# A change to a kernel

A Trainium2 kernel in Tile for eight cores. Each change is traced through the code before it is run; then its result is given, and at the end why.

## The inputs

From the reference program:

~~~python
kernel_name = 'mk_hybrid_d1_jaxref_r8_85569f'
~~~

The reference program's inputs, by name, type and shape, before any split over the cores:

~~~text
L0_attn_a_hidden_states: bfloat16 [2, 1024, 512]
L0_attn_a_Wq: bfloat16 [512, 512]
L0_attn_a_Wc: bfloat16 [512, 64]
L0_attn_a_Wk: bfloat16 [64, 512]
L0_attn_a_Wv: bfloat16 [64, 512]
L0_attn_a_Wo: bfloat16 [512, 512]
L0_attn_b_w_attn: bfloat16 [512, 1536]
L0_attn_b_b_attn: bfloat16 [1536]
L0_attn_b_w_proj: bfloat16 [512, 512]
L0_attn_b_b_proj: bfloat16 [512]
L0_ffn_lora_A: bfloat16 [8, 16, 512]
L0_ffn_lora_B: bfloat16 [8, 512, 16]
L0_ffn_W: bfloat16 [512, 512]
L0_ffn_bias: bfloat16 [512]
L0_ffn_lora_weights: bfloat16 [8]
~~~

## The kernel

This version passes the check below.

~~~python
import math
import ml_dtypes
import numpy as np
import concourse.bass as bass
import concourse.tile as tile
from concourse import mybir
from concourse.libnrt import PhysicalAddress, get_dma_mask_from_physical, logical_to_physical_core_id
BF = mybir.dt.bfloat16
F32 = mybir.dt.float32
HF = mybir.dt.float16
ALU = mybir.AluOpType
ACTF = mybir.ActivationFunctionType
POOL = mybir.EngineType.Pool
NODE = 128
EPS = 1e-5
CHUNKS = [(0, 4), (4, 2), (6, 2)]
SHIFT_A = 60.0
SHIFT_B = 50.0
RATE = 2.0
AHEAD = 4
LAG = 4
def input_shard_spec():
    return {}
def _phys(lg, par):
    return logical_to_physical_core_id(lg, par, trn_type="TRN2")
def _engines(ps, dsts, per):
    taken, out = 0, []
    for pd in dsts:
        free = get_dma_mask_from_physical(ps, pd) & ~taken
        mine = [e for e in range(16) if free >> e & 1][:per]
        assert len(mine) == per, (ps, pd, hex(free))
        m = sum(1 << e for e in mine)
        taken |= m
        out.append(m)
    return out
def _bf(a):
    return np.asarray(a, np.float32).astype(ml_dtypes.bfloat16)
def _tables():
    pos = np.arange(1024, dtype=np.float32)
    inv = (1.0 / np.float32(10000.0) ** (np.arange(0, 16, 2, dtype=np.float32) / np.float32(16))).astype(np.float32)
    fr = inv[:, None] * pos[None, :]
    cos16 = np.cos(np.concatenate([fr, fr], 0)).astype(np.float32)
    sin16 = np.sin(np.concatenate([fr, fr], 0)).astype(np.float32)
    sin16[:8] *= -1.0
    cos = np.tile(cos16, (8, 1))
    sin = np.tile(sin16, (8, 1))
    base = np.float32(2 ** (-2 ** (-(math.log2(32) - 3))))
    slopes = (base ** np.arange(1, 33, dtype=np.float32)).astype(np.float32)
    s16 = slopes * np.float32(16)
    s1 = _bf(s16).astype(np.float32)
    s2 = _bf(s16 - s1).astype(np.float32)
    ph, pl = np.floor(pos / 32) * 32, pos % 32
    qrow = np.stack([np.ones_like(pos)] * 3 + [ph, pl, ph, pl, np.zeros_like(pos)])
    krow = np.zeros((4, 8, 8, 1024), np.float32)
    for g in range(4):
        for i in range(8):
            h = 8 * g + i
            t = (s1[h].astype(np.float64) + s2[h].astype(np.float64)) * pos
            for j in range(3):
                krow[g, j, i] = _bf(t).astype(np.float32)
                t = t - krow[g, j, i]
            krow[g, 3:5, i] = -s1[h]
            krow[g, 5:7, i] = -s2[h]
    hm = np.zeros((128, 8), np.float32)
    for h in range(8):
        hm[16 * h:16 * h + 16, h] = 1.0
    return cos.astype(np.float16), sin.astype(np.float16), _bf(qrow), _bf(krow), _bf(np.eye(128)), hm
class Kern:
    def __init__(self, tc, ins, outs):
        self.tc, self.nc, self.ins, self.out = tc, tc.nc, ins, outs[0]
        self.i = {k.replace("L0_", ""): v for k, v in ins.items()}
    def sb(self, shape, dt, name):
        return self.pool.tile(shape, dt, name=name)
    def ms(self, shape, dt):
        return self.psum.tile(shape, dt, name="ms", tag="ms", bufs=2)
    def load(self):
        nc, I = self.nc, self.i
        cos, sin, qrow, krow, ident, hm = _tables()
        t = {n: nc.inline_tensor(a, name="tb_" + n) for n, a in
             dict(cos=cos, sin=sin, qrow=qrow, krow=krow, ident=ident, hm=hm).items()}
        sb = self.sb
        S, A = nc.sync, nc.scalar
        self.xt = sb([128, 8, 512], BF, "xt")
        self.id_t = sb([128, 128], BF, "ident")
        self.hm = sb([128, 8], F32, "hm")
        self.wq = sb([128, 4, 128], BF, "wq")
        self.wqr = sb([128, 4, 8, 2, 8], BF, "wqr")
        self.wc = sb([128, 4, 128], BF, "wc")
        self.wk = sb([128, 128], BF, "wk")
        self.wkr = sb([128, 8, 2, 8], BF, "wkr")
        self.wv = sb([128, 128], BF, "wv")
        self.cos = sb([128, 1024], HF, "cos")
        self.sin = sb([128, 1024], HF, "sin")
        self.ident = self.id_t[:]
        for w in (self.wc, self.wk, self.wv):
            nc.vector.memset(w[:], 0.0)
        for grp in range(2):
            lo = 64 * (1 - grp)
            nc.gpsimd.memset(self.qb[lo:lo + 64, grp, :], 0.0)
            nc.gpsimd.memset(self.kzb[lo:lo + 64, 4 * grp:4 * grp + 4, :].rearrange("p a c -> p (a c)"), 0.0)
        A.dma_start(out=self.id_t[:], in_=t["ident"][:, :])
        A.dma_start(out=self.wc[:, :, 0:64], in_=I["attn_a_Wc"][:, :].rearrange("(k p) c -> p k c", p=128))
        A.dma_start(out=self.cos[:], in_=t["cos"][:, :])
        A.dma_start(out=self.sin[:], in_=t["sin"][:, :])
        A.dma_start(out=self.hm[:], in_=t["hm"][:, :])
        pid = S.partition_id()
        g, b = pid % 4, pid // 4
        xr = I["attn_a_hidden_states"][:, :, :].rearrange("b (t p) d -> p (b t) d", p=128)
        cols = bass.ds(g * 128, 128)
        for i in range(2):
            S.dma_start(out=self.xt[:, 2 * i:2 * i + 2, :], in_=xr[:, bass.ds(b * 8 + 2 * i, 2), :])
        S.dma_start(out=self.wk[0:64, :], in_=I["attn_a_Wk"][:, cols])
        S.dma_start(out=self.wq[:], in_=I["attn_a_Wq"][:, cols].rearrange("(k p) c -> p k c", p=128))
        S.dma_start(out=self.wv[0:64, :], in_=I["attn_a_Wv"][:, cols])
        for i in range(2, 4):
            S.dma_start(out=self.xt[:, 2 * i:2 * i + 2, :], in_=xr[:, bass.ds(b * 8 + 2 * i, 2), :])
        self.xo = sb([128, 2, 512], BF, "xo")
        self.wo = sb([128, 4, 512], BF, "wo")
        self.wp = sb([128, 4, 512], BF, "wp")
        self.w = sb([128, 4, 512], BF, "w")
        self.la = sb([128, 512], BF, "la")
        self.lb = sb([128, 4, 8, 16], BF, "lb")
        self.lw = sb([128, 1], BF, "lw")
        self.br = sb([128, 2, 512], BF, "br")
        self.wat = sb([128, 4, 3, 128], BF, "wat")
        self.bqk = sb([128, 2], BF, "bqk")
        self.bv = sb([128, 128], BF, "bv")
        S.dma_start(out=self.w[:], in_=I["ffn_W"][:, :].rearrange("(o p) d -> p o d", p=128))
        S.dma_start(out=self.la[:], in_=I["ffn_lora_A"][:, :, :].rearrange("n r d -> (n r) d"))
        for o in range(4):
            S.dma_start(out=self.lb[:, o], in_=I["ffn_lora_B"][:, 128 * o:128 * o + 128, :].rearrange("n p r -> p n r"))
        for n in range(8):
            S.dma_start(out=self.lw[16 * n:16 * n + 16, :],
                        in_=I["ffn_lora_weights"][n:n + 1].rearrange("(a b) -> a b", b=1).broadcast_to([16, 1]))
        for s in range(2):
            S.dma_start(out=self.xo[:, s:s + 1, :], in_=xr[:, bass.ds(b * 8 + 4 * s + g, 1), :])
        S.dma_start(out=self.wo[:], in_=I["attn_a_Wo"][:, :].rearrange("(k p) c -> p k c", p=128))
        S.dma_start(out=self.br[:, 0, :], in_=I["ffn_bias"][:].rearrange("(a d) -> a d", a=1).broadcast_to([128, 512]))
        S.dma_start(out=self.br[:, 1, :], in_=I["attn_b_b_proj"][:].rearrange("(a d) -> a d", a=1).broadcast_to([128, 512]))
        war = I["attn_b_w_attn"][:, :].rearrange("(k p) (s c) -> p k s c", p=128, s=3)
        for s in (1, 0, 2):
            S.dma_start(out=self.wat[:, :, s, :], in_=war[:, :, s, cols])
        ba = I["attn_b_b_attn"][:].rearrange("(s c o) -> s c o", s=3, o=1)
        for s in range(2):
            S.dma_start(out=self.bqk[:, s:s + 1], in_=ba[s, cols, :])
        S.dma_start(out=self.bv[:], in_=I["attn_b_b_attn"][:].rearrange("(s a c) -> s a c", s=3, a=1)[2, :, cols].broadcast_to([128, 128]))
        for grp in range(2):
            lo = 64 * (1 - grp)
            S.dma_start(out=self.qb[lo:lo + 8, grp, :], in_=t["qrow"][:, :])
            S.dma_start(out=self.kzb[lo:lo + 8, 4 * grp:4 * grp + 4, :],
                        in_=t["krow"][bass.ds(g, 1), :, 4 * grp:4 * grp + 4, :].rearrange("o p a c -> (o p) a c"))
        S.dma_start(out=self.wp[:], in_=I["attn_b_w_proj"][:, :].rearrange("(k p) c -> p k c", p=128))
    def clear(self):
        G = self.nc.gpsimd
        G.memset(self.va[:].rearrange("p a b c -> p (a b) c")[:, :, 16:17], 1.0)
        G.memset(self.vb[:].rearrange("p a b c -> p (a b) c")[:, :, 16:17], 1.0)
        for f in self.fin:
            G.memset(f[:].rearrange("p a b c -> p (a b c)"), 0.0)
    def transpose_out(self, xn, dst, eng, dt=BF):
        nc = self.nc
        ps = self.ms([128, 4, 128], dt)
        ident = self.ident if dt == BF else self.ident_h[:]
        for k in range(4):
            nc.tensor.transpose(ps[:, k, :], xn[:, 128 * k:128 * k + 128], ident)
        if eng == "act":
            nc.scalar.copy(out=dst, in_=ps[:])
        else:
            nc.vector.tensor_copy(out=dst, in_=ps[:])
    def ln_pre(self, h):
        nc = self.nc
        st = self.wk_pool.tile([128, 4, 6], F32, name="st", tag="st")
        mv = self.wk_pool.tile([128, 4, 2], F32, name="mv", tag="mv")
        rs = self.wk_pool.tile([128, 4], F32, name="rs", tag="rs")
        for half in range(2):
            for j in (2 * half, 2 * half + 1):
                nc.vector.bn_stats(out=st[:, j, :], in_=self.xt[:, 4 * h + j, :])
                nc.vector.bn_aggr(out=mv[:, j, :], in_=st[:, j, :])
            sl = slice(2 * half, 2 * half + 2)
            if h == 0:
                nc.scalar.activation(out=rs[:, sl], in_=mv[:, sl, 1], func=ACTF.Ln, bias=self.eps[:])
                nc.scalar.activation(out=rs[:, sl], in_=rs[:, sl], func=ACTF.Exp, scale=-0.5)
            else:
                nc.vector.tensor_scalar(out=rs[:, sl], in0=mv[:, sl, 1], scalar1=EPS, scalar2=None, op0=ALU.add)
                nc.gpsimd.tensor_tensor(out=rs[:, sl], in0=rs[:, sl], in1=self.mhalf[:].broadcast_to([128, 2]), op=ALU.pow)
            yield 1.6
        xn = {}
        for j in range(5):
            if j < 4:
                xn[j] = self.wk_pool.tile([128, 512], HF, name="xn", tag="xn", bufs=3)
                nc.vector.tensor_scalar(out=xn[j][:], in0=self.xt[:, 4 * h + j, :], scalar1=mv[:, j, 0:1], scalar2=rs[:, j:j + 1],
                                        op0=ALU.subtract, op1=ALU.mult)
            if j > 0:
                t = 4 * h + j - 1
                self.transpose_out(xn[j - 1], self.lnT[:, :, 128 * t:128 * t + 128], "act" if h == 0 and j % 2 else "dve", HF)
            yield 0.9
    def evac(self, out, in_, h):
        if h == 0:
            self.nc.scalar.copy(out=out, in_=in_)
        else:
            self.nc.vector.tensor_copy(out=out, in_=in_)
    def lat(self, h):
        nc = self.nc
        ps = self.ms([128, 512], F32)
        for k in range(4):
            nc.tensor.matmul(ps[:], lhsT=self.wc[:, k, :], rhs=self.lnT[:, k, 512 * h:512 * h + 512], start=k == 0, stop=k == 3)
            if k < 3:
                yield 0
        self.evac(self.latT[:, 512 * h:512 * h + 512], ps[:], h)
        yield 1.0
    def rope(self, get, dst, h, eng=None):
        nc = self.nc
        sl = slice(512 * h, 512 * h + 512)
        t = []
        for v, tab in enumerate((self.cos, self.sin)):
            ps = self.ms([128, 512], F32)
            for _ in get(v, ps):
                yield 0
            x = self.wk_pool.tile([128, 512], F32, name=f"t{v}", tag=f"t{v}")
            nc.vector.tensor_tensor(out=x[:], in0=ps[:], in1=tab[:, sl], op=ALU.mult)
            t.append(x)
            yield 0.3
        (eng or nc.vector).tensor_tensor(out=dst, in0=t[0][:], in1=t[1][:], op=ALU.add)
    def q_a(self, h):
        nc = self.nc
        def get(v, ps):
            for k in range(4):
                w = self.wq[:, k, :] if v == 0 else self.wqr[:, k].rearrange("p a b c -> p (a b c)")
                nc.tensor.matmul(ps[:], lhsT=w, rhs=self.lnT[:, k, 512 * h:512 * h + 512], start=k == 0, stop=k == 3)
                if k < 3:
                    yield
        yield from self.rope(get, self.qa[:, 512 * h:512 * h + 512], h)
        self.done.add(("q", h))
    def k_a(self, h):
        nc = self.nc
        def get(v, ps):
            w = self.wk[:] if v == 0 else self.wkr[:].rearrange("p a b c -> p (a b c)")
            nc.tensor.matmul(ps[:], lhsT=w, rhs=self.latT[:, 512 * h:512 * h + 512], start=True, stop=True)
            return ()
        kc = self.wk_pool.tile([128, 512], HF, name="kc", tag="kc", bufs=2)
        yield from self.rope(get, kc[:], h, nc.gpsimd if h == 0 else None)
        self.kc_a[h] = kc
    def kz_a(self, h, hs):
        for i in hs:
            self.done.add(("k", h, i))
            self.nc.vector.tensor_scalar(out=self.kza[:, i, 512 * h:512 * h + 512], in0=self.kc_a[h][:], scalar1=self.hm[:, i:i + 1],
                                         scalar2=None, op0=ALU.mult)
    def v_a(self, h):
        nc = self.nc
        ps = self.ms([128, 4, 128], F32)
        for j in range(4):
            t = 4 * h + j
            nc.tensor.matmul(ps[:, j, :], lhsT=self.latT[:, 128 * t:128 * t + 128], rhs=self.wv[:], start=True, stop=True)
        self.evac(self.va[:, 4 * h:4 * h + 4, :, 0:16], ps[:].rearrange("p t (h d) -> p t h d", h=8), h)
        self.done.add(("v", h))
        yield 0.5
    def prep_early(self):
        nc = self.nc
        self.ident_h = self.sb([128, 128], HF, "identh")
        nc.scalar.copy(out=self.ident_h[:], in_=self.ident)
        for half in range(2):
            nc.gpsimd.tensor_copy(out=self.wkr[:, :, half, :],
                                  in_=self.wk[:].rearrange("p (h s d) -> p h s d", h=8, s=2)[:, :, 1 - half, :])
        for half in range(2):
            nc.gpsimd.tensor_copy(out=self.wqr[:, :, :, half, :],
                                  in_=self.wq[:].rearrange("p k (h s d) -> p k h s d", h=8, s=2)[:, :, :, 1 - half, :])
    def prep_lora(self):
        nc = self.nc
        self.lbT = self.sb([128, 512], BF, "lbT")
        self.weff = self.sb([128, 4, 512], BF, "weff")
        lw32 = self.sb([128, 1], F32, "lw32")
        nc.vector.tensor_scalar(out=lw32[:], in0=self.lw[:], scalar1=2.0, scalar2=None, op0=ALU.mult)
        ps = self.ms([128, 512], BF)
        for o in range(4):
            nc.tensor.transpose(ps[:, 128 * o:128 * o + 128], self.lb[:, o].rearrange("p n r -> p (n r)"), self.ident)
        nc.vector.tensor_scalar(out=self.lbT[:], in0=ps[:], scalar1=lw32[:], scalar2=None, op0=ALU.mult)
        self.bqk32 = self.sb([128, 2], F32, "bqk32")
        nc.vector.tensor_copy(out=self.bqk32[:], in_=self.bqk[:])
        yield 1.2
        for d in range(4):
            ps = self.ms([128, 512], F32)
            nc.tensor.matmul(ps[:], lhsT=self.la[:, 128 * d:128 * d + 128], rhs=self.lbT[:], start=True, stop=False, skip_group_check=True)
            yield 0
            for o in range(4):
                nc.tensor.matmul(ps[:, 128 * o:128 * o + 128], lhsT=self.w[:, o, 128 * d:128 * d + 128], rhs=self.ident,
                                 start=False, stop=o == 3, skip_group_check=True)
            nc.vector.tensor_copy(out=self.weff[:, d, :], in_=ps[:])
            yield 0.5
    def sc(self):
        return self.psum.tile([128, 2, 512], F32, name="sc", tag="sc", bufs=2)
    def units(self, ph):
        us = []
        for c, (t0, nt) in enumerate(CHUNKS):
            nh = 4 // nt
            nhg = 8 // nh
            last = 7 if ph == "a" else t0 + nt - 1
            order = [(hg, kt) for hg in range(nhg) for kt in range(last + 1)]
            if ph == "a" and c == 0:
                order = [(hg, kt) for half in range(2) for hg in range(nhg) for kt in range(4 * half, 4 * half + 4)]
            for hg, kt in order:
                us.append(dict(ph=ph, c=c, t0=t0, nt=nt, nh=nh, hg=hg, hs=range(hg * nh, hg * nh + nh), kt=kt,
                               qs=t0 if ph == "a" else max(t0, kt),
                               bank=(ph, c, hg // 4), hb=4 * nh, first=kt == 0 and hg % 4 == 0, last=kt == last,
                               fin=kt == last and hg % 4 == 3,
                               end=kt == last and hg == nhg - 1, begin=kt == 0 and hg == 0))
        return us
    def S(self, u):
        nc = self.nc
        sc = u["sc"] = self.psum.tile([128, 512], F32, name="sc", tag="sc", bufs=4)
        n = 128 * (u["t0"] + u["nt"] - u["qs"])
        u["n"], u["W"] = n, 128 * u["nt"]
        for i, h in enumerate(u["hs"]):
            o = sc[:, i * u["W"]:i * u["W"] + n]
            kt = slice(128 * u["kt"], 128 * u["kt"] + 128)
            q = slice(128 * u["qs"], 128 * u["qs"] + n)
            kz, qq = (self.kza, self.qa[:, q]) if u["ph"] == "a" else (self.kzb, self.qb[:, h // 4, q])
            nc.tensor.matmul(o, lhsT=kz[:, h, kt], rhs=qq, start=True, stop=True, skip_group_check=True)
    def E(self, u):
        nc = self.nc
        n, W, nh = u["n"], u["W"], u["nh"]
        p = u["p"] = self.wk_pool.tile([128, 512], BF, name="pt", tag="pt", bufs=10)
        src = u["sc"][:].rearrange("p (h w) -> p h w", w=W)[:, :, 0:n]
        dst = p[:].rearrange("p (h w) -> p h w", w=W)[:, :, 0:n]
        if u["ph"] == "a":
            nc.scalar.activation(out=dst, in_=src, func=ACTF.Exp, scale=0.25, bias=-SHIFT_A)
        else:
            nc.scalar.activation(out=dst, in_=src, func=ACTF.Exp, scale=1.0 / 16.0, bias=-SHIFT_B)
            if u["kt"] >= u["t0"]:
                d = dst[:, :, 0:128]
                nc.vector.tensor_tensor(out=d, in0=d, in1=self.tri[:].rearrange("p (o q) -> p o q", o=1).broadcast_to([128, nh, 128]),
                                        op=ALU.mult)
    def PV(self, u):
        nc = self.nc
        first = u["first"]
        if first:
            self.pvs[u["bank"]] = self.psum.tile([128, 512], F32, name="pv", tag="pv", bufs=2)
        pv = self.pvs[u["bank"]]
        v = self.va if u["ph"] == "a" else self.vb
        d = u["qs"] - u["t0"]
        for i, h in enumerate(u["hs"]):
            for j in range(d, u["nt"]):
                idx = 17 * (j * u["hb"] + h % u["hb"])
                nc.tensor.matmul(pv[:, idx:idx + 17],
                                 lhsT=u["p"][:, i * u["W"] + 128 * (j - d):i * u["W"] + 128 * (j - d) + 128],
                                 rhs=v[:, u["kt"], h, :], start=first, stop=u["last"], skip_group_check=True)
                first = False
        if u["fin"]:
            self.norm(u)
    def norm(self, u):
        nc = self.nc
        nt, hb, t0 = u["nt"], u["hb"], u["t0"]
        h0 = u["hs"][0] // hb * hb
        rc = self.rc[:, 1 if u["ph"] == "b" else 0, t0:t0 + nt, h0:h0 + hb]
        pv = self.pvs[u["bank"]][:, 0:17 * nt * hb].rearrange("p (j h e) -> p j h e", e=17, h=hb)
        nc.vector.reciprocal(out=rc, in_=pv[:, :, :, 16])
        dst = self.at[u["ph"]][:, t0:t0 + nt, h0:h0 + hb, :]
        nc.vector.tensor_tensor(out=dst, in0=pv[:, :, :, 0:16],
                                in1=rc.rearrange("p j (h o) -> p j h o", o=1).broadcast_to([128, nt, hb, 16]), op=ALU.mult)
    def att_out(self, ph, c):
        nc = self.nc
        yield 1.0
        t0, nt = CHUNKS[c]
        ps = self.ms([128, 4, 128], BF)
        for j in range(nt):
            nc.tensor.transpose(ps[:, j, :], self.at[ph][:, t0 + j].rearrange("p h d -> p (h d)"), self.ident)
        nc.vector.tensor_copy(out=self.atT[ph][:, t0:t0 + nt, :], in_=ps[:, 0:nt, :])
        yield 0.6
        self.send_tiles(ph, c)
        yield 2.6
    def arms(self):
        for arm in self.tc.SwitchCoreId([POOL], n=4 * NODE):
            r = arm.logical % 8
            base = (arm.logical - r) % NODE
            par = arm.node_id_4 & 1
            yield arm, r, [_phys(base + j, par) for j in range(8)]
    def tr(self, src, dst, pd, m, sem):
        pa = PhysicalAddress.from_phys(pd)
        return bass.RemoteDMATransfer(dma_engine_mask=m, src=src, dst=bass.Dst(dst, rid=pa.rid, pnc=pa.pnc, write_sem=sem.sem))
    def send_tiles(self, ph, c):
        t0, nt = CHUNKS[c]
        sem, recv = self.sem[ph][c], self.a2[ph][c]
        for arm, r, ps in self.arms():
            own = [ps[r // 4 * 4 + j] for j in range(4)]
            ms = _engines(arm.pa.phys, own, 4)
            self.cc.remote_dma_fused([self.tr(self.atT[ph][:, t0 + (j - t0) % nt, :], recv[:, r % 4, :], own[j], ms[j], sem)
                                      for j in range(4)])
    def recv_tiles(self, ph, c):
        self.cc.wait_inc(self.sem[ph][c], 16, acquire=[self.a2[ph][c][:]])
    def send_ln(self, c):
        t0, nt = CHUNKS[c]
        sem = self.sem["g"][c]
        for arm, r, ps in self.arms():
            if r % 4 in [(t0 + j) % 4 for j in range(nt)]:
                dst = [ps[r // 4 * 4 + j] for j in range(4)]
                ms = _engines(arm.pa.phys, dst, 4)
                t = 4 * (t0 // 4) + r % 4
                self.cc.remote_dma_fused([self.tr(self.l2o[c][:], self.l2[c][:, t - t0], dst[j], ms[j], sem) for j in range(4)])
    def recv_ln(self, c):
        self.cc.wait_inc(self.sem["g"][c], 4 * CHUNKS[c][1], acquire=[self.l2[c][:]])
    def send_out(self, c):
        t0, nt = CHUNKS[c]
        sem = self.sem["o"][c]
        recv = self.fin[c]
        for arm, r, ps in self.arms():
            if r % 4 in [(t0 + j) % 4 for j in range(nt)]:
                m = _engines(arm.pa.phys, [ps[0]], 8)
                j = r % 4 - t0 % 4
                self.cc.remote_dma_fused([self.tr(self.x4[c][:], recv[:, r // 4, j], ps[0], m[0], sem)])
            if r == 0:
                self.cc.wait_inc(sem, 2 * nt * 8, acquire=[recv[:]])
    def store(self, c):
        t0, nt = CHUNKS[c]
        for b in range(2):
            (self.nc.scalar if c == 2 and b else self.nc.sync).dma_start(out=self.out[b, 128 * t0:128 * (t0 + nt), :].rearrange("(t p) d -> p t d", p=128),
                                   in_=self.fin[c][:, b])
    def ln_tile(self, x):
        nc = self.nc
        st = self.wk_pool.tile([128, 6], F32, name="st1", tag="st1")
        mv = self.wk_pool.tile([128, 2], F32, name="mv1", tag="mv1")
        rs = self.wk_pool.tile([128, 1], F32, name="rs1", tag="rs1")
        nc.vector.bn_stats(out=st[:], in_=x[:])
        nc.vector.bn_aggr(out=mv[:], in_=st[:])
        nc.vector.tensor_scalar(out=mv[:, 1:2], in0=mv[:, 1:2], scalar1=EPS, scalar2=None, op0=ALU.add)
        yield 1.1
        nc.gpsimd.tensor_tensor(out=rs[:], in0=mv[:, 1:2], in1=self.mhalf[:], op=ALU.pow)
        yield 0.9
        xn = self.wk_pool.tile([128, 512], BF, name="xn1", tag="xn1")
        nc.vector.tensor_scalar(out=xn[:], in0=x[:], scalar1=mv[:, 0:1], scalar2=rs[:], op0=ALU.subtract, op1=ALU.mult)
        return xn
    def lin(self, lhs, w):
        nc = self.nc
        ps = self.ms([128, 512], F32)
        for k in range(4):
            nc.tensor.matmul(ps[:], lhsT=lhs(k), rhs=w[:, k, :], start=k == 0, stop=k == 3)
            if k < 3:
                yield 0
        return ps
    def padd(self, x, which, name):
        y = self.wk_pool.tile([128, 512], F32, name=name, tag=name, bufs=2)
        self.nc.vector.tensor_tensor(out=y[:], in0=x[:], in1=self.br[:, which, :], op=ALU.add)
        return y
    def ffn(self, xn, res, dst):
        nc = self.nc
        lT = self.wk_pool.tile([128, 4, 128], BF, name="lT", tag="lT")
        self.transpose_out(xn, lT[:], "dve")
        yield 0.9
        ps = yield from self.lin(lambda k: lT[:, k, :], self.weff)
        nc.vector.tensor_tensor(out=dst[:], in0=ps[:], in1=res[:], op=ALU.add)
    def mid(self, c):
        nc = self.nc
        slot = 0 if c == 0 else 1
        yield from self.att_out("a", c)
        self.recv_tiles("a", c)
        ps = yield from self.lin(lambda k: self.a2["a"][c][:, k, :], self.wo)
        x1 = self.wk_pool.tile([128, 512], F32, name="x1", tag="x1", bufs=2)
        nc.vector.tensor_tensor(out=x1[:], in0=ps[:], in1=self.xo[:, slot, :], op=ALU.add)
        xn = yield from self.ln_tile(x1)
        x1b = self.padd(x1, 0, "x1b")
        yield 0.8
        x2 = self.wk_pool.tile([128, 512], F32, name="x2", tag="x2", bufs=2)
        yield from self.ffn(xn, x1b, x2)
        xn = yield from self.ln_tile(x2)
        self.nc.vector.tensor_tensor(out=self.x2[c][:], in0=x2[:], in1=self.br[:, 1, :], op=ALU.add)
        yield 0.8
        self.transpose_out(xn, self.l2o[c][:], "dve")
        yield 0.6
        self.send_ln(c)
        self.spawn(self.qkv(c), 3.4, 2, ("b", c))
    def qkv(self, c):
        nc = self.nc
        t0, nt = CHUNKS[c]
        n = 128 * nt
        sl = slice(128 * t0, 128 * t0 + n)
        l2 = self.l2[c]
        self.recv_ln(c)
        for s in (1, 0):
            ps = self.ms([128, 512], F32)
            for k in range(4):
                nc.tensor.matmul(ps[:, 0:n], lhsT=self.wat[:, k, s, :], rhs=l2[:, :, k, :], start=k == 0, stop=k == 3)
                if k < 3 and (nt == 4 or k == 1):
                    yield 0
            if s == 0:
                for grp in range(2):
                    r = slice(64 * grp, 64 * grp + 64)
                    nc.vector.tensor_scalar(out=self.qb[r, grp, sl], in0=ps[r, 0:n], scalar1=self.bqk32[r, 0:1], scalar2=None, op0=ALU.add)
            else:
                kc = self.wk_pool.tile([128, 512], BF, name="kcb", tag="kcb", bufs=2)
                nc.vector.tensor_scalar(out=kc[:, 0:n], in0=ps[:, 0:n], scalar1=self.bqk32[:, 1:2], scalar2=None, op0=ALU.add)
                for i in range(8):
                    r = slice(64 * (i // 4), 64 * (i // 4) + 64)
                    nc.vector.tensor_scalar(out=self.kzb[r, i, sl], in0=kc[r, 0:n], scalar1=self.hm[r, i:i + 1],
                                            scalar2=None, op0=ALU.mult)
            yield 0.5
        ps = self.ms([128, 4, 128], F32)
        for j in range(nt):
            for k in range(4):
                nc.tensor.matmul(ps[:, j, :], lhsT=l2[:, j, k, :], rhs=self.wat[:, k, 2, :], start=k == 0, stop=k == 3)
            if j < nt - 1:
                yield 0
        nc.vector.tensor_tensor(out=self.vb[:, t0:t0 + nt, :, 0:16], in0=ps[:, 0:nt].rearrange("p t (h d) -> p t h d", h=8),
                                in1=self.bv[:].rearrange("p (o h d) -> p o h d", o=1, h=8).broadcast_to([128, nt, 8, 16]), op=ALU.add)
        self.done.add(("b", c))
        yield 0.5
    def tail(self, c):
        nc = self.nc
        yield from self.att_out("b", c)
        self.recv_tiles("b", c)
        ps = yield from self.lin(lambda k: self.a2["b"][c][:, k, :], self.wp)
        x3 = self.wk_pool.tile([128, 512], F32, name="x3", tag="x3", bufs=2)
        nc.vector.tensor_tensor(out=x3[:], in0=ps[:], in1=self.x2[c][:], op=ALU.add)
        xn = yield from self.ln_tile(x3)
        x3b = self.padd(x3, 0, "x3b")
        yield 0.8
        yield from self.ffn(xn, x3b, self.x4[c])
        self.send_out(c)
        self.store(c)
        yield 0.5
    def run(self):
        tc, nc = self.tc, self.nc
        with (
            tc.sbuf_pool(name="sb", bufs=1) as self.pool,
            tc.sbuf_pool(name="wkp", bufs=2) as self.wk_pool,
            tc.tile_pool(name="ps", bufs=1, space=bass.MemoryType.PSUM) as self.psum,
        ):
            sb = self.sb
            self.eps = sb([128, 1], F32, "eps")
            self.mhalf = sb([128, 1], F32, "mhalf")
            self.pvs = {}
            self.wps = None
            self.done = set()
            self.zt = sb([128, 512], BF, "zt")
            nc.gpsimd.memset(self.zt[:], 0.0)
            self.rc = sb([128, 2, 8, 8], F32, "rc")
            self.lnT = sb([128, 4, 1024], HF, "lnT")
            self.latT = sb([128, 1024], HF, "latT")
            self.qa = sb([128, 1024], HF, "qa")
            self.kza = sb([128, 8, 1024], HF, "kza")
            self.va = sb([128, 8, 8, 17], BF, "va")
            self.vb = sb([128, 8, 8, 17], BF, "vb")
            self.qb = sb([128, 2, 1024], BF, "qb")
            self.kzb = sb([128, 8, 1024], BF, "kzb")
            self.kc_a = {}
            self.at = {p: sb([128, 8, 8, 16], BF, "at" + p) for p in "ab"}
            self.atT = {p: sb([128, 8, 128], BF, "atT" + p) for p in "ab"}
            self.a2 = {p: [sb([128, 4, 128], BF, f"a2{p}{c}") for c in range(3)] for p in "ab"}
            self.l2o = [sb([128, 4, 128], BF, f"l2o{c}") for c in range(3)]
            self.l2 = [sb([128, nt, 4, 128], BF, f"l2_{c}") for c, (_, nt) in enumerate(CHUNKS)]
            self.x2 = [sb([128, 512], F32, f"x2_{c}") for c in range(3)]
            self.x4 = [sb([128, 512], BF, f"x4_{c}") for c in range(3)]
            self.fin = [sb([128, 2, nt, 512], BF, f"fin{c}") for c, (_, nt) in enumerate(CHUNKS)]
            nc.vector.memset(self.eps[:], EPS)
            nc.vector.memset(self.mhalf[:], -0.5)
            nc.scalar.preload_act_table_set("natural_log_exp_and_others")
            self.load()
            self.prep_early()
            self.clear()
            self.tri = sb([128, 128], BF, "tri")
            nc.gpsimd.memset(self.tri[:], 1.0)
            nc.gpsimd.affine_select(out=self.tri[:], in_=self.tri[:], pattern=[[1, 128]], compare_op=ALU.is_ge, fill=0.0,
                                    base=0, channel_multiplier=-1)
            shared = [t[:] for p in "ab" for t in self.a2[p]] + [t[:] for t in self.l2] + [t[:] for t in self.fin]
            with tc.collective(replica_groups=[list(range(8))], shared_outs=shared, sems=12) as self.cc:
                s = self.cc.sems
                self.sem = {"a": s[0:3], "b": s[3:6], "g": s[6:9], "o": s[9:12]}
                with tc.manual_schedule(engines={mybir.EngineType.PE, mybir.EngineType.Activation, mybir.EngineType.DVE, POOL}):
                    self.body()
    def warm(self, n):
        if self.wps is None:
            self.wps = self.psum.tile([128, 512], F32, name="wps", tag="pv", bufs=2)
        ps = self.wps
        for _ in range(n):
            self.nc.tensor.matmul(ps[:], lhsT=self.zt[:, 0:128], rhs=self.zt[:], start=True, stop=True)
    def body(self):
        def go(gen, n=0):
            for _ in gen:
                pass
        self.warm(16)
        g = self.ln_pre(0)
        next(g)
        next(g)
        next(g)
        for _ in g:
            self.warm(2)
        go(self.lat(0))
        self.warm(2)
        qg = self.q_a(0)
        while next(qg) == 0:
            pass
        go(self.k_a(0))
        go(qg)
        self.kz_a(0, range(2))
        go(self.v_a(0))
        def half1():
            self.kz_a(0, (2, 3))
            g = self.ln_pre(1)
            yield next(g)
            self.kz_a(0, (4, 5))
            yield next(g)
            self.kz_a(0, (6, 7))
            yield from g
            yield from self.lat(1)
            yield from self.k_a(1)
            self.kz_a(1, range(2))
            yield from self.v_a(1)
            for i in range(2, 8, 2):
                self.kz_a(1, [i, i + 1])
                yield 0.5
            yield from self.q_a(1)
            yield from self.prep_lora()
        us = self.units("a") + self.units("b")
        N = len(us)
        end = {(u["ph"], u["c"]): k for k, u in enumerate(us) if u["end"]}
        starts = {0: [(half1(), 0, "a")]}
        for c in range(3):
            starts.setdefault(end["a", c] + LAG, []).append((self.mid(c), 1, ("b", c)))
        for c in range(2):
            starts.setdefault(end["b", c] + LAG, []).append((self.tail(c), 3, None))
        active = []
        hold = None
        now = credit = 0.0
        count = 0
        def spawn(gen, wait, prio, what):
            nonlocal count
            active.append([prio, count, gen, now + wait, what])
            active.sort(key=lambda a: a[:2])
            count += 1
        self.spawn = spawn
        def step(item):
            nonlocal hold
            r = next(item[2], None)
            hold = item if r == 0 else None
            if r is None:
                active.remove(item)
            elif r > 0:
                item[3] = now + r
        def need(what, *keys):
            for key in keys:
                while key not in self.done:
                    step(hold if hold is not None else next(a for a in active if a[4] == what))
        for u in us[:AHEAD]:
            self.S(u)
        for k, u in enumerate(us):
            self.E(u)
            if k + AHEAD < N:
                nxt = us[k + AHEAD]
                if nxt["ph"] == "a":
                    need("a", ("q", nxt["c"] > 0), *[("k", nxt["kt"] // 4, h) for h in nxt["hs"]])
                else:
                    need(("b", nxt["c"]), ("b", nxt["c"]))
                self.S(nxt)
            if k >= LAG:
                if us[k - LAG]["ph"] == "a":
                    need("a", ("v", us[k - LAG]["kt"] // 4))
                self.PV(us[k - LAG])
            for gen, prio, what in starts.pop(k, []):
                spawn(gen, 0, prio, what)
            cols = u["n"] * u["nh"]
            steps = 0
            credit = min(credit + RATE * cols / 512, 1.99)
            while credit >= 1.0:
                item = hold or next((a for a in active if a[3] <= now), None)
                if item is None:
                    break
                step(item)
                steps += 1
                credit -= 1.0
            now += max(cols * 0.000833 + 0.051, cols * 0.00071 + 0.27 * steps)
        for u in us[-LAG:]:
            self.PV(u)
        while active:
            step(active[0])
        self.wps = None
        for wait in self.tail(2):
            if wait >= 0.8:
                self.warm(int(wait / 0.27))
def kernel(tc, ins, outs):
    Kern(tc, ins, outs).run()
~~~

## The check

Each version is built for the chip and then run in the instruction-level simulator with its race detector on. The run must end, and the outputs must be finite and agree with the reference within bounds. A version can fail by a data race, a semaphore race, a deadlock, NaN or inf, wrong values, a read of memory that it has not written, or a refusal by the build. The simulator fills memory that was never written with NaN and refuses most reads of bytes that still belong to an earlier tile. Tile gives a tile its slot at its first write; tiles of one tag take their slots in the order in which the code first writes them, while other ready work may be reordered; a deadlock over slots is found when the kernel is built.

## Change 1, to the kernel above

~~~diff
--- before.py
+++ after.py
@@ -13,7 +13,8 @@
 POOL = mybir.EngineType.Pool
 NODE = 128
 EPS = 1e-5
-CHUNKS = [(0, 4), (4, 2), (6, 2)]
+CHUNKS = [(0, 4), (4, 4)]
+NC = len(CHUNKS)
 SHIFT_A = 60.0
 SHIFT_B = 50.0
 RATE = 2.0
@@ -79,6 +80,7 @@
         t = {n: nc.inline_tensor(a, name="tb_" + n) for n, a in
              dict(cos=cos, sin=sin, qrow=qrow, krow=krow, ident=ident, hm=hm).items()}
         sb = self.sb
+        self.tb = t
         S, A = nc.sync, nc.scalar
         self.xt = sb([128, 8, 512], BF, "xt")
         self.id_t = sb([128, 128], BF, "ident")
@@ -94,10 +96,6 @@
         self.ident = self.id_t[:]
         for w in (self.wc, self.wk, self.wv):
             nc.vector.memset(w[:], 0.0)
-        for grp in range(2):
-            lo = 64 * (1 - grp)
-            nc.gpsimd.memset(self.qb[lo:lo + 64, grp, :], 0.0)
-            nc.gpsimd.memset(self.kzb[lo:lo + 64, 4 * grp:4 * grp + 4, :].rearrange("p a c -> p (a c)"), 0.0)
         A.dma_start(out=self.id_t[:], in_=t["ident"][:, :])
         A.dma_start(out=self.wc[:, :, 0:64], in_=I["attn_a_Wc"][:, :].rearrange("(k p) c -> p k c", p=128))
         A.dma_start(out=self.cos[:], in_=t["cos"][:, :])
@@ -105,6 +103,7 @@
         A.dma_start(out=self.hm[:], in_=t["hm"][:, :])
         pid = S.partition_id()
         g, b = pid % 4, pid // 4
+        self.g = g
         xr = I["attn_a_hidden_states"][:, :, :].rearrange("b (t p) d -> p (b t) d", p=128)
         cols = bass.ds(g * 128, 128)
         for i in range(2):
@@ -144,18 +143,19 @@
         for s in range(2):
             S.dma_start(out=self.bqk[:, s:s + 1], in_=ba[s, cols, :])
         S.dma_start(out=self.bv[:], in_=I["attn_b_b_attn"][:].rearrange("(s a c) -> s a c", s=3, a=1)[2, :, cols].broadcast_to([128, 128]))
+        S.dma_start(out=self.wp[:], in_=I["attn_b_w_proj"][:, :].rearrange("(k p) c -> p k c", p=128))
+    def clear(self):
+        nc, G, S, t, g = self.nc, self.nc.gpsimd, self.nc.sync, self.tb, self.g
+        for grp in range(2):
+            lo = 64 * (1 - grp)
+            nc.gpsimd.memset(self.qb[lo:lo + 64, grp, :], 0.0)
+            nc.gpsimd.memset(self.kzb[lo:lo + 64, 4 * grp:4 * grp + 4, :].rearrange("p a c -> p (a c)"), 0.0)
         for grp in range(2):
             lo = 64 * (1 - grp)
             S.dma_start(out=self.qb[lo:lo + 8, grp, :], in_=t["qrow"][:, :])
             S.dma_start(out=self.kzb[lo:lo + 8, 4 * grp:4 * grp + 4, :],
                         in_=t["krow"][bass.ds(g, 1), :, 4 * grp:4 * grp + 4, :].rearrange("o p a c -> (o p) a c"))
-        S.dma_start(out=self.wp[:], in_=I["attn_b_w_proj"][:, :].rearrange("(k p) c -> p k c", p=128))
-    def clear(self):
-        G = self.nc.gpsimd
-        G.memset(self.va[:].rearrange("p a b c -> p (a b) c")[:, :, 16:17], 1.0)
         G.memset(self.vb[:].rearrange("p a b c -> p (a b) c")[:, :, 16:17], 1.0)
-        for f in self.fin:
-            G.memset(f[:].rearrange("p a b c -> p (a b c)"), 0.0)
     def transpose_out(self, xn, dst, eng, dt=BF):
         nc = self.nc
         ps = self.ms([128, 4, 128], dt)
@@ -294,13 +294,13 @@
             nhg = 8 // nh
             last = 7 if ph == "a" else t0 + nt - 1
             order = [(hg, kt) for hg in range(nhg) for kt in range(last + 1)]
-            if ph == "a" and c == 0:
+            if c == (0 if ph == "a" else NC - 1):
                 order = [(hg, kt) for half in range(2) for hg in range(nhg) for kt in range(4 * half, 4 * half + 4)]
             for hg, kt in order:
                 us.append(dict(ph=ph, c=c, t0=t0, nt=nt, nh=nh, hg=hg, hs=range(hg * nh, hg * nh + nh), kt=kt,
                                qs=t0 if ph == "a" else max(t0, kt),
                                bank=(ph, c, hg // 4), hb=4 * nh, first=kt == 0 and hg % 4 == 0, last=kt == last,
-                               fin=kt == last and hg % 4 == 3,
+                               fin=kt == last and hg % 4 == 3, diag=ph == "b" and kt >= t0,
                                end=kt == last and hg == nhg - 1, begin=kt == 0 and hg == 0))
         return us
     def S(self, u):
@@ -324,7 +324,7 @@
             nc.scalar.activation(out=dst, in_=src, func=ACTF.Exp, scale=0.25, bias=-SHIFT_A)
         else:
             nc.scalar.activation(out=dst, in_=src, func=ACTF.Exp, scale=1.0 / 16.0, bias=-SHIFT_B)
-            if u["kt"] >= u["t0"]:
+            if u["diag"]:
                 d = dst[:, :, 0:128]
                 nc.vector.tensor_tensor(out=d, in0=d, in1=self.tri[:].rearrange("p (o q) -> p o q", o=1).broadcast_to([128, nh, 128]),
                                         op=ALU.mult)
@@ -363,7 +363,7 @@
         for j in range(nt):
             nc.tensor.transpose(ps[:, j, :], self.at[ph][:, t0 + j].rearrange("p h d -> p (h d)"), self.ident)
         nc.vector.tensor_copy(out=self.atT[ph][:, t0:t0 + nt, :], in_=ps[:, 0:nt, :])
-        yield 0.6
+        yield -0.6
         self.send_tiles(ph, c)
         yield 2.6
     def arms(self):
@@ -410,7 +410,7 @@
     def store(self, c):
         t0, nt = CHUNKS[c]
         for b in range(2):
-            (self.nc.scalar if c == 2 and b else self.nc.sync).dma_start(out=self.out[b, 128 * t0:128 * (t0 + nt), :].rearrange("(t p) d -> p t d", p=128),
+            (self.nc.scalar if c == NC - 1 and b else self.nc.sync).dma_start(out=self.out[b, 128 * t0:128 * (t0 + nt), :].rearrange("(t p) d -> p t d", p=128),
                                    in_=self.fin[c][:, b])
     def ln_tile(self, x):
         nc = self.nc
@@ -420,9 +420,9 @@
         nc.vector.bn_stats(out=st[:], in_=x[:])
         nc.vector.bn_aggr(out=mv[:], in_=st[:])
         nc.vector.tensor_scalar(out=mv[:, 1:2], in0=mv[:, 1:2], scalar1=EPS, scalar2=None, op0=ALU.add)
-        yield 1.1
+        yield -1.1
         nc.gpsimd.tensor_tensor(out=rs[:], in0=mv[:, 1:2], in1=self.mhalf[:], op=ALU.pow)
-        yield 0.9
+        yield -0.9
         xn = self.wk_pool.tile([128, 512], BF, name="xn1", tag="xn1")
         nc.vector.tensor_scalar(out=xn[:], in0=x[:], scalar1=mv[:, 0:1], scalar2=rs[:], op0=ALU.subtract, op1=ALU.mult)
         return xn
@@ -462,9 +462,9 @@
         self.nc.vector.tensor_tensor(out=self.x2[c][:], in0=x2[:], in1=self.br[:, 1, :], op=ALU.add)
         yield 0.8
         self.transpose_out(xn, self.l2o[c][:], "dve")
-        yield 0.6
+        yield -0.6
         self.send_ln(c)
-        self.spawn(self.qkv(c), 3.4, 2, ("b", c))
+        self.spawn(self.qkv(c), 3.4, 2, "b")
     def qkv(self, c):
         nc = self.nc
         t0, nt = CHUNKS[c]
@@ -472,7 +472,7 @@
         sl = slice(128 * t0, 128 * t0 + n)
         l2 = self.l2[c]
         self.recv_ln(c)
-        for s in (1, 0):
+        for s in (0, 1):
             ps = self.ms([128, 512], F32)
             for k in range(4):
                 nc.tensor.matmul(ps[:, 0:n], lhsT=self.wat[:, k, s, :], rhs=l2[:, :, k, :], start=k == 0, stop=k == 3)
@@ -482,6 +482,7 @@
                 for grp in range(2):
                     r = slice(64 * grp, 64 * grp + 64)
                     nc.vector.tensor_scalar(out=self.qb[r, grp, sl], in0=ps[r, 0:n], scalar1=self.bqk32[r, 0:1], scalar2=None, op0=ALU.add)
+                self.done.add(("bq", c))
             else:
                 kc = self.wk_pool.tile([128, 512], BF, name="kcb", tag="kcb", bufs=2)
                 nc.vector.tensor_scalar(out=kc[:, 0:n], in0=ps[:, 0:n], scalar1=self.bqk32[:, 1:2], scalar2=None, op0=ALU.add)
@@ -489,6 +490,7 @@
                     r = slice(64 * (i // 4), 64 * (i // 4) + 64)
                     nc.vector.tensor_scalar(out=self.kzb[r, i, sl], in0=kc[r, 0:n], scalar1=self.hm[r, i:i + 1],
                                             scalar2=None, op0=ALU.mult)
+                self.done.add(("bk", c))
             yield 0.5
         ps = self.ms([128, 4, 128], F32)
         for j in range(nt):
@@ -498,7 +500,7 @@
                 yield 0
         nc.vector.tensor_tensor(out=self.vb[:, t0:t0 + nt, :, 0:16], in0=ps[:, 0:nt].rearrange("p t (h d) -> p t h d", h=8),
                                 in1=self.bv[:].rearrange("p (o h d) -> p o h d", o=1, h=8).broadcast_to([128, nt, 8, 16]), op=ALU.add)
-        self.done.add(("b", c))
+        self.done.add(("bv", c))
         yield 0.5
     def tail(self, c):
         nc = self.nc
@@ -541,26 +543,27 @@
             self.kc_a = {}
             self.at = {p: sb([128, 8, 8, 16], BF, "at" + p) for p in "ab"}
             self.atT = {p: sb([128, 8, 128], BF, "atT" + p) for p in "ab"}
-            self.a2 = {p: [sb([128, 4, 128], BF, f"a2{p}{c}") for c in range(3)] for p in "ab"}
-            self.l2o = [sb([128, 4, 128], BF, f"l2o{c}") for c in range(3)]
+            self.a2 = {p: [sb([128, 4, 128], BF, f"a2{p}{c}") for c in range(NC)] for p in "ab"}
+            self.l2o = [sb([128, 4, 128], BF, f"l2o{c}") for c in range(NC)]
             self.l2 = [sb([128, nt, 4, 128], BF, f"l2_{c}") for c, (_, nt) in enumerate(CHUNKS)]
-            self.x2 = [sb([128, 512], F32, f"x2_{c}") for c in range(3)]
-            self.x4 = [sb([128, 512], BF, f"x4_{c}") for c in range(3)]
+            self.x2 = [sb([128, 512], F32, f"x2_{c}") for c in range(NC)]
+            self.x4 = [sb([128, 512], BF, f"x4_{c}") for c in range(NC)]
             self.fin = [sb([128, 2, nt, 512], BF, f"fin{c}") for c, (_, nt) in enumerate(CHUNKS)]
             nc.vector.memset(self.eps[:], EPS)
             nc.vector.memset(self.mhalf[:], -0.5)
             nc.scalar.preload_act_table_set("natural_log_exp_and_others")
             self.load()
+            for f, eng in zip(self.fin, (nc.vector, nc.gpsimd)):
+                eng.memset(f[:].rearrange("p a b c -> p (a b c)"), 0.0)
             self.prep_early()
-            self.clear()
             self.tri = sb([128, 128], BF, "tri")
             nc.gpsimd.memset(self.tri[:], 1.0)
             nc.gpsimd.affine_select(out=self.tri[:], in_=self.tri[:], pattern=[[1, 128]], compare_op=ALU.is_ge, fill=0.0,
                                     base=0, channel_multiplier=-1)
             shared = [t[:] for p in "ab" for t in self.a2[p]] + [t[:] for t in self.l2] + [t[:] for t in self.fin]
-            with tc.collective(replica_groups=[list(range(8))], shared_outs=shared, sems=12) as self.cc:
+            with tc.collective(replica_groups=[list(range(8))], shared_outs=shared, sems=4 * NC) as self.cc:
                 s = self.cc.sems
-                self.sem = {"a": s[0:3], "b": s[3:6], "g": s[6:9], "o": s[9:12]}
+                self.sem = {k: s[NC * i:NC * i + NC] for i, k in enumerate("abgo")}
                 with tc.manual_schedule(engines={mybir.EngineType.PE, mybir.EngineType.Activation, mybir.EngineType.DVE, POOL}):
                     self.body()
     def warm(self, n):
@@ -574,6 +577,7 @@
             for _ in gen:
                 pass
         self.warm(16)
+        self.nc.gpsimd.memset(self.va[:].rearrange("p a b c -> p (a b) c")[:, :, 16:17], 1.0)
         g = self.ln_pre(0)
         next(g)
         next(g)
@@ -589,6 +593,7 @@
         go(qg)
         self.kz_a(0, range(2))
         go(self.v_a(0))
+        self.clear()
         def half1():
             self.kz_a(0, (2, 3))
             g = self.ln_pre(1)
@@ -608,68 +613,78 @@
             yield from self.prep_lora()
         us = self.units("a") + self.units("b")
         N = len(us)
-        end = {(u["ph"], u["c"]): k for k, u in enumerate(us) if u["end"]}
+        end = {(u["ph"], u["c"]): id(u) for u in us if u["end"]}
         starts = {0: [(half1(), 0, "a")]}
-        for c in range(3):
-            starts.setdefault(end["a", c] + LAG, []).append((self.mid(c), 1, ("b", c)))
-        for c in range(2):
-            starts.setdefault(end["b", c] + LAG, []).append((self.tail(c), 3, None))
+        for c in range(NC):
+            starts.setdefault(end["a", c], []).append((self.mid(c), 1, "b"))
+        for c in range(NC - 1):
+            starts.setdefault(end["b", c], []).append((self.tail(c), 3, None))
         active = []
         hold = None
         now = credit = 0.0
         count = 0
         def spawn(gen, wait, prio, what):
             nonlocal count
-            active.append([prio, count, gen, now + wait, what])
+            active.append([prio, count, gen, now + wait, what, True])
             active.sort(key=lambda a: a[:2])
             count += 1
         self.spawn = spawn
         def step(item):
             nonlocal hold
             r = next(item[2], None)
-            hold = item if r == 0 else None
+            if item[5]:
+                hold = item if r == 0 else None
             if r is None:
                 active.remove(item)
-            elif r > 0:
-                item[3] = now + r
+            else:
+                item[3] = now + abs(r)
+                item[5] = r >= 0
         def need(what, *keys):
             for key in keys:
                 while key not in self.done:
                     step(hold if hold is not None else next(a for a in active if a[4] == what))
+        pend = []
+        def pv(k, lag):
+            while pend and k - pend[0][0] >= (LAG if pend[0][1]["diag"] else lag):
+                u = pend.pop(0)[1]
+                need(u["ph"], ("v" if u["ph"] == "a" else "bv", u["kt"] // 4))
+                self.PV(u)
+                for gen, prio, what in starts.pop(id(u), []):
+                    spawn(gen, 0, prio, what)
         for u in us[:AHEAD]:
             self.S(u)
+        for gen, prio, what in starts.pop(0):
+            spawn(gen, 0, prio, what)
         for k, u in enumerate(us):
             self.E(u)
+            pend.append((k, u))
             if k + AHEAD < N:
                 nxt = us[k + AHEAD]
                 if nxt["ph"] == "a":
                     need("a", ("q", nxt["c"] > 0), *[("k", nxt["kt"] // 4, h) for h in nxt["hs"]])
                 else:
-                    need(("b", nxt["c"]), ("b", nxt["c"]))
+                    need("b", ("bq", nxt["c"]), ("bk", nxt["kt"] // 4))
                 self.S(nxt)
-            if k >= LAG:
-                if us[k - LAG]["ph"] == "a":
-                    need("a", ("v", us[k - LAG]["kt"] // 4))
-                self.PV(us[k - LAG])
-            for gen, prio, what in starts.pop(k, []):
-                spawn(gen, 0, prio, what)
+            pv(k, 1)
             cols = u["n"] * u["nh"]
             steps = 0
-            credit = min(credit + RATE * cols / 512, 1.99)
+            credit = min(credit + RATE * cols / 512, 2.5)
+            for item in [a for a in active if not a[5] and a[3] <= now]:
+                step(item)
             while credit >= 1.0:
-                item = hold or next((a for a in active if a[3] <= now), None)
+                item = hold or next((a for a in active if a[5] and a[3] <= now), None)
                 if item is None:
                     break
                 step(item)
                 steps += 1
                 credit -= 1.0
             now += max(cols * 0.000833 + 0.051, cols * 0.00071 + 0.27 * steps)
-        for u in us[-LAG:]:
-            self.PV(u)
+        pv(N + LAG, 0)
         while active:
-            step(active[0])
+            step(hold or active[0])
         self.wps = None
-        for wait in self.tail(2):
+        for wait in self.tail(NC - 1):
+            wait = abs(wait)
             if wait >= 0.8:
                 self.warm(int(wait / 0.27))
 def kernel(tc, ins, outs):
~~~

### Trace

1. Hunks in order.
- `CHUNKS` becomes (0,4),(4,4), with `NC = 2`.
- `self.tb` and `self.g` are kept.
- The `qb`/`kzb` memsets and the qrow/krow DMAs move from `load` into `clear`; the `wp` DMA stays in `load`.
- `clear` loses the `va` and `fin` memsets.
- `units`: split order also for ("b",1); new key `diag`, used in `E`.
- Some yields turn negative. `store` tests `NC - 1`.
- `qkv` does s=0 first and sets `bq`, `bk`, `bv`. Label `"b"`.
- Tile lists and semaphores shrink: 4*NC = 8.
- `fin` memsets go on DVE and Pool before `prep_early`; the `va` memset and `clear()` move into `body`.
- Driver: `pend`/`pv`, spawn after PV, free items (`item[5]`), tail(NC-1).

2. Chunk arithmetic. Chunk 1 has t0=4, nt=4, so nh=1, nhg=8, hb=4. In `PV` the largest idx is 17*(3*4+3)=255, ending at column 272 of 512, so one bank holds it. `mid` uses slot 1, and `xo[:, 1]` is tile 4+g. `send_tiles` sends `atT[:, 4 + (j-4)%4]` = tile 4+j to own[j], which matches that slot.

3. Semaphore totals. `send_tiles`: 4 senders of 4 engines give 16; the wait is 16. `send_ln`: (4+j)%4 covers all of 0..3, t = 4+r%4, t-t0 = 0..3; each core receives 4*4=16, and the wait is `4 * CHUNKS[c][1]` = 16. `send_out`: j = r%4 - 0, all 8 cores send with 8 engines, 64; the wait is 2*4*8 = 64. The slices s[0:2], s[2:4], s[4:6], s[6:8] are disjoint and each semaphore is used once.

4. Does the split order for ("b",1) break PSUM accumulation? Order: hg 0..7 with kt 0..3, then hg 0..7 with kt 4..7. Banks ("b",1,0) and ("b",1,1) are open together, in two tiles of tag pv, bufs=2. `first` is true only for hg 0 or 4 at kt 0, whose first matmul clears bits over its whole bank; the Trainium skill's PSUM page says later writes overwrite where clear and add where set. Every column (j,h) is written at kt 0..3 and then added to. At kt=5, d=1, j runs 1..3, and p is indexed from 128*(j-1): correct. `fin` at hg 3, kt 7 comes after all four heads of bank 0. Both banks of ("b",0) had their `norm` earlier in FIFO order, so both slots are free.

5. Slots of the other PSUM tags. `wps` takes one pv slot, ("a",0,0) the other, ("a",0,1) follows `wps`, whose last matmul was in `warm(2)` before the units. sc: S(k+4) comes after E(k), 4 buffers. pt: at most five units are pending against bufs=10. Banks: 4+2+2 = 8.

6. The `pv` loop. At k=1, PV(0) goes; a diag unit waits until k-idx ≥ 4; popping is FIFO. At the end pv(204,0) with N = 64+64+32+40... checking ("b",1): 8 heads by 8 kt = 64, so N=224 and the call is pv(228,0). The last index 223 gives 5 ≥ 4, so all drain. `starts` keys are ids of live dicts plus 0, which is popped first.

7. Can a free item corrupt `hold` and leave two `ms` tiles open in a cycle? Resumptions after negative yields: `send_tiles` then 2.6; the pow then -0.9; the `tensor_scalar` plus `padd` (or the `x2` add) then 0.8; `send_ln` then spawn and end. None allocates `ms` and none yields 0, so skipping the `hold` update is harmless. The step that reaches a negative yield has item[5] true and sets `hold` to None. The final loop uses `hold or active[0]`.

8. Can `need` find no item? S(128) is written at k=124; mid(0) was spawned at PV(63), k=64, labelled "b", and spawns qkv(0) before it ends. S(160) at k=156 needs bq 1; mid(1) was spawned at k=128. S(192) needs bk 1, served by qkv(1). If bv 0 is missing while mid(1) is active, priority 1 runs mid(1) first, then qkv(0): a delay, with no missing entry. tail(0), label None, appears only after PV(159), diag, at k=163.

9. Is `self.weff` there when mid(0) reaches `ffn`? q 1 is forced at k=60, leaving `prep_lora`: about nine steps and 3.2 units of timer, at priority 0. Each unit adds about 0.48 or more, so it ends near k=70. mid(0), from k=64, must pass 1.0+0.6+2.6+1.1+0.9+0.8 = 7.0 before `ffn`, no earlier than about k=78. No `need("b")` hurries it before k=124.

10. Who writes each byte of `qb` and `kzb` before S(128)? Group 0: `clear` zeroes rows 64..127, DMA fills 64..71; qkv writes rows 0..63. Group 1 is the mirror. Chunk 1 columns come from qkv(1), demanded through bq and bk. For kt<4 only bk 0 is needed, and those are the chunk 0 columns. The memset-to-DMA order inside `clear` is a tracked write-after-write on one tile. `self.g` is the same expression on the Sync engine, used before any Pool switch arm.

11. `va` column 16: memset at the start of `body`, before PV(0); columns 0..15 come from `v_a`. `vb` column 16 is set in `clear`. `zip(self.fin, ...)` has two and two, so both `fin` tiles are written before the collective opens, and non-root cores' `store` reads zeros. DVE and Pool memsets into SBUF are legal.

12. Could the cores wait in a cycle? The schedule is the same text on every core. Each `recv_*` follows its own core's send, and Pool keeps program order under the manual schedule. In `send_out` core 0 sends before it waits. Free steps change positions identically everywhere.

13. Work tags with bufs=2 (`mv1`, `rs1`, `xn1`): mid(0) ends before S(128), mid(1) by S(160), before tail(0) begins; at most one live `ln_tile` at a time. Final tail: `abs(wait)` gives 4 warm matmuls for 1.1, on a new pv tile after every PV. SBUF shrinks: the `fin` and `l2` totals are equal and there is one less each of `x2`, `x4`, `l2o` and two `a2`.

14. Weighing. No count, slot or coverage fault appears. The riskiest new access is S of phase b reading `kzb` and `qb` whose zero and bias rows now come from the late `clear()`; it is closed by `self.clear()` standing before every unit, with `need("b", ("bq", ...), ("bk", ...))` for the rest. A small doubt stays over the dynamic `bass.ds(g, 1)` DMA inside the collective. The forecast is a pass.

Verdict before the run: it passes the check (chance of passing: 87 in 100).

### Result

The version passed the check.

## Why change 1 passed

A near version failed with a data race:

~~~text
concourse.bass_interp.WorkerRaceCondition: Worker process crashed during simulation: 1 (exit code 1)
Worker 1 raised bass_rust.RaceCondition: Multi-core race on fin0_132: prior op issued by core 0, current op issued by core 6 (detected on core 0)
WRITE(fin0_132) without proper synchronization with prior op WRITE(fin0_132) which is core 0 Pool instruction #20, but this WRITE is only synchronized with core 0 Pool instructions through #4.
Prior Instruction I-339 :  PL Memset wait:S[DMAHOSTGEN0_88]>=16 out=[dt.bfloat16@fin0_132_set:[[4096, 128], [1, 4096]]] mode=Const constant=0  update:S[Pool_88]++1 layer=timed_kernel
[cut]
~~~

From that version to this one:

~~~diff
--- before.py
+++ after.py
@@ -157,6 +157,4 @@
                         in_=t["krow"][bass.ds(g, 1), :, 4 * grp:4 * grp + 4, :].rearrange("o p a c -> (o p) a c"))
         G.memset(self.vb[:].rearrange("p a b c -> p (a b) c")[:, :, 16:17], 1.0)
-        for f in self.fin:
-            G.memset(f[:].rearrange("p a b c -> p (a b c)"), 0.0)
     def transpose_out(self, xn, dst, eng, dt=BF):
         nc = self.nc
@@ -556,4 +554,6 @@
             nc.scalar.preload_act_table_set("natural_log_exp_and_others")
             self.load()
+            for f, eng in zip(self.fin, (nc.vector, nc.gpsimd)):
+                eng.memset(f[:].rearrange("p a b c -> p (a b c)"), 0.0)
             self.prep_early()
             self.tri = sb([128, 128], BF, "tri")
~~~

The easiest place to break was the zeroing of `fin`. `fin` is in `shared`, so `send_out` on other cores writes core 0's `fin`. The change moves `self.clear()` into `body`, which runs inside `tc.collective`.

In the near version the `fin` memsets were still in `clear`. The message names core 0 Pool instruction #20, a Memset over `[4096, 128]` bf16, which fits `[128, 2, 4, 512]`. Core 6's write was synchronized with core 0's Pool only through #4, so the late memset was unordered with it and could wipe arrived data.

Here `for f, eng in zip(self.fin, (nc.vector, nc.gpsimd))` zeroes both tiles after `self.load()`, before the collective opens. The original kernel had the same protection, because `self.clear()` then stood before `with tc.collective`. The deciding rule, that a local write made before the collective opens is ordered before peers' writes, likely comes from that entry. It is read from the message and the two runs. What stays in `clear` (`qb`, `kzb`, `vb`) is not in `shared`, so local tracking orders it.

The other schedule edits hold through `need` and counts of 16, 16 and 64.

On a chip. No chip run of this version is shown, and a pass in the simulator leaves that open.

The trace in hindsight. The forecast was right. Step 11 decided it ("before the collective opens"), but it argued only initialization and never the race with peers' writes; step 14 ranked the local `qb`/`kzb` rows as riskier.

Step 7: "The step that reaches a negative yield has item[5] true" is false for -0.9, which a free step reaches with it False; `hold` stays untouched.

Step 9: "q 1 is forced at k=60" and "it ends near k=70" are false. Followed through the driver's credit and timers, `half1` sets q 1 near k=30 and finishes `prep_lora` before k=40, unforced. Units with steps do add more than 0.48 (0.3635+0.54=0.90 for two), but `mid(0)` waits through most of its units, so its `ffn` starts near k=80. The bound of about k=78 stands, and `weff` is ready even earlier than the step says.

Step 12: "sends before it waits" is false as an engine wait, since `wait_inc` executes nothing there and the acquired buffers' later accesses wait.

Step 6's "pv(204,0)" and 40 were corrected there to 228 and 64. The pass settles the `bass.ds(g, 1)` doubt for the simulator.

To carry over. When initialization moves later in a multi-core kernel, list which initialized tiles are in `shared_outs` and check that their local writes still stand before the collective opens; purely local tiles may follow it.
